# A change to a kernel

A Trainium2 kernel in raw Bass. Each change is traced through the code before it is run; then its result is given, and at the end why.

## The inputs

From the reference program:

~~~python
kernel_name = 'mk_xattn_ffn_d1_seqx_r4_4917d7'
~~~

The reference program's inputs, by name, type and shape:

~~~text
x: float32 [16, 256, 256]
ctx_768: float32 [16, 256, 192]
L0_xattn_w_q: float32 [256, 1024]
L0_xattn_w_k: float32 [192, 1024]
L0_xattn_w_v: float32 [192, 1024]
L0_xattn_w_o: float32 [1024, 256]
L0_xattn_b_o: float32 [256]
L0_ffn_router_w: float32 [256, 8]
L0_ffn_router_b: float32 [8]
L0_ffn_w1: float32 [8, 256, 1024]
L0_ffn_b1: float32 [8, 1024]
L0_ffn_w2: float32 [8, 1024, 256]
L0_ffn_b2: float32 [8, 256]
~~~

## The kernel

This version passes the check below. Parts that the changes do not touch are left out, as marked.

~~~python
from contextlib import ExitStack
import concourse.bass as bass
from concourse import mybir
F32 = mybir.dt.float32
F32R = mybir.dt.float32r
BF16 = mybir.dt.bfloat16
I32 = mybir.dt.int32
ALU = mybir.AluOpType
ACT = mybir.ActivationFunctionType
AX = mybir.AxisListType
P = 128
B, S, D = 16, 256, 256
CD = 192
HD = 64
INNER = 1024
PAIRS = INNER // P
ST = S // P
DC = D // P
NE, HID = 8, 1024
HC = HID // P
N = B * S
CAP = -(-N * 5 // (NE * 4))
ET = CAP // P
# ... lines 24 to 27 left out
ROW = D + 1 + NE
HALF = CAP // 2
PERIODS = B * PAIRS // 2
PER_B = PAIRS // 2
UNITS = 4
XRING = 4
TURNS = -(-ET // 2)
# ... lines 35 to 39 left out
def timeline():
    def steps(names, n):
        return [(name, n) for name in names.split()]
    xt, q, k = "xt xt_hi xt_lo", "q q_hi q_lo", "k k_hi k_lo"
    half = ("inv0 norm0 norm1", "inv1 norm2 norm3")
# ... lines 45 to 48 left out
    out += [*steps("q q_hi", 1), ("vsplit", 0), ("ctx", 1), *steps("scores max0 max1 exp0", 0), ("q_lo", 1),
            *steps("max2 max3", 0), ("split_hi", 4), *steps(k, 1), ("exp1", 0), ("split_lo", 4),
            *steps("exp2 exp3 v v_sb", 0), ("split_hi", 5), *steps(half[0], 0)]
    for m in range(1, PERIODS - 2):
# ... lines 53 to 59 left out
        out += steps("max2 max3", m)
        out += [("slot", b - 3)] if r == 2 and 3 <= b else []
        out += steps(pv, m - 2) if m >= 2 else []
        if r == 3 and 2 <= b:
            out += [("logits", b - 2)]
        if r == 3 and 2 <= b:
            out += [("exp2", m), ("bias", b - 2)]
        if r == 1 and 2 <= b:
# ... lines 68 to 75 stand in the diff
        if r == 0 and b + 1 < B:
            out += [("ctx", b + 1)]
        out += {1: [("vsplit", 1)], 2: [("ln1", 1), ("constants", 0)], 3: [("residual", 0), ("residual", 1)],
                4: [("vsplit", 2)], 5: [("vsplit", 3)]}.get(m, [])
        if 3 <= b:
            out += {0: steps("gate_exp gate compare", b - 3), 3: steps("pick scatter", b - 3)}.get(r, [])
        if r == 1 and 2 <= b:
            out += [("ln2", b - 2)]
        if r == 3 and b + 2 < B:
            out += [("ln1", b + 2), ("residual", b + 2)]
        out += [*(steps("turn2 copy2", m - 1) if r != 3 else []), ("v_sb", m)]
        if r == (1 if b else 2) and b + 1 < B:
            out += steps(xt, b + 1)
        if r == 2 and 2 <= b:
# ... lines 90 to 95 stand in the diff
            out += [("o", ST * (b - 2) + 1)]
        out += steps("turn3 copy3", m - 1)
        if r == 1 and 3 <= b:
            out += [("pos", b - 3)]
    c, d, e, m, z = B - 3, B - 2, B - 1, PERIODS - 2, PERIODS - 1
    o0, o1 = ST * e, ST * e + 1
    out += [("scores", m), ("pv", m - 2), ("q", z), ("turn0", m - 1), ("k", z), ("x2t", c), ("turn1", m - 1), ("v", m),
# ... lines 103 to 126 stand in the diff
    n = w.shape[1] // (WSPLITS // 2)
    return w[:, cut * n:(cut + 1) * n, :]
TIMELINE = timeline()
WORK_BANKS = 3
TURN_BANK = (4, 0, 1, 4)
APART = {("x2t", B - 2): 2, ("logits", B - 2): 3, ("pos", B - 2): 4, ("logits", B - 1): 4}
GATHER = ((2, 3), (0, 1))
UP_BANK = (6, 2)
# ... lines 135 to 140 left out
def build(nc, x, ctxt, wq, wk, wv, wo, bo, rw, rb, w1, b1, w2, b2, out):
    es = ExitStack()
    with es:
        sems = {}
        def sem(name):
            if name not in sems:
                sems[name] = es.enter_context(nc.semaphore("s_" + name))
            return sems[name]
        def sb(stack, name, shape, dt=F32):
            return stack.enter_context(nc.sbuf_tensor(name, [P, *shape], dt))
        psum = es.enter_context(nc.psum_tensor("psum", [P, 8, 512], F32))
# ... lines 152 to 181 left out
        row = sb(rest, "row", [3, ST, ROW])
# ... lines 183 to 201 left out
        logit, lshift, lexp, gates = (sb(rest, n, [ST, NE]) for n in ("logit", "lshift", "lexp", "gates"))
        lmax, lsum, linv = (sb(rest, n, [ST]) for n in ("lmax", "lsum", "linv"))
        above, equal = (sb(rest, n, [ST, NE, NE]) for n in ("above", "equal"))
        rank, slot, valid, lowkey, highkey = (sb(rest, n, [ST, NE])
                                              for n in ("rank", "slot", "valid", "lowkey", "highkey"))
        chosen = sb(rest, "chosen", [ST, NE], BF16)
        before = sb(rest, "before", [NE], BF16)
        pick, same = (sb(rest, n, [2, ST]) for n in ("pick", "same"))
# ... lines 210 to 214 left out
        w1h, w1l, w2h, w2l = [], [], [], []
# ... lines 216 to 222 left out
        bufh, bufl = (sb(late, n, [2, DC, CAP], F32R) for n in ("bufh", "bufl"))
# ... lines 224 to 228 left out
        spread_hi = [xth[:, h, :, :] for h in range(2)]
        spread_lo = [xtl[:, h, :, :] for h in range(2)]
        onehot = [[flat(a[:, :, :, :])[:, 0:CAP] for a in pair] for pair in ((qh, ql), (kh, kl))]
        numbers_i, numbers = v[:, 0, 0, 0:CAP].bitcast(I32), v[:, 0, 1, 0:CAP]
# ... lines 233 to 262 left out
        def _(sp):
# ... lines 264 to 270 left out
                    sp.wait_ge(sem("ctx"), b - 1)
# ... lines 272 to 314 left out
            sp.dma_start(out_rows[N:N + CAP, :].rearrange("(s p) w -> p s w", p=P),
                         blank[:, :, 0:D]).then_inc(sem("spare_clear"), 16)
            def load_w(e):
                if e >= 1:
                    sp.wait_ge(sem("wsplit_hi"), WSPLITS * e)
                    sp.wait_ge(sem("wsplit_lo"), WSPLITS * e)
                sp.dma_start(w1r[:, :, :], w1[e].rearrange("(k p) n -> p k n", p=P)).then_inc(sem("w1_in"), 16)
                sp.dma_start(w2r[:, :, :], w2[e].rearrange("(k p) n -> p k n", p=P)).then_inc(sem("w2_in"), 16)
# ... lines 323 to 332 left out
            def load_base():
                for r in range(3):
                    sp.wait_ge(sem(f"scatter{r}"), 16 * 2 * ST * ((B - r) // 3))
                sp.wait_ge(sem("turn"), UNITS * (PERIODS - 1))
                sp.dma_start(base_rows, table[0:CAP, 0:D].rearrange("(s p) w -> p s w", p=P))\
                  .then_inc(sem("base_in"), 16)
            for b in range(B):
# ... lines 340 to 342 left out
                if b + XRING < B:
                    load_x(b + XRING)
                sp.dma_start(out_rows[b * S:(b + 1) * S, :].rearrange("(t p) d -> p t d", p=P),
                             x2[:, b % 2, :, :]).then_inc(sem(f"x2_out{b % 2}"), 16)
                if b == B - 3:
                    sp.wait_ge(sem("q"), PERIODS)
# ... lines 349 to 360 stand in the diff
                if e + 1 < NE:
                    load_rows(e + 1)
            sp.wait_ge(sem("added"), 16 * ET * NE)
        @block.gpsimd
        def _(pool):
            done = [0]
            def link(ins):
                done[0] += 1
                ins.then_inc(sem("pool"), 1)
                pool.wait_ge(sem("pool"), done[0])
            def link_as(name, ins):
                ins.then_inc(sem(name), 1)
                told[name] = told.get(name, 0) + 1
                pool.wait_ge(sem(name), told[name])
# ... lines 375 to 379 left out
            def ctx(b):
# ... lines 381 to 389 left out
                link_as("ctx", pool.tensor_tensor(c0l[:, p, :], c0[:, p, :], c0h[:, p, :].bitcast(F32),
                                                  ALU.subtract))
            def inverse_root(which, n):
                if which == "ln2" and n == B - 1:
                    pool.wait_ge(sem("stat"), ST)
# ... lines 395 to 405 left out
            def vsplit(w):
# ... lines 407 to 409 left out
                pool.tensor_tensor(rest_, whole, head.bitcast(F32), ALU.subtract).then_inc(sem("vsplit"), 1)
            def split_w(piece):
                part, cut = divmod(piece, WSPLITS // 2)
                pool.wait_ge(sem("wsplit_hi"), piece + 1)
                pool.tensor_tensor(w_piece((w1l, w2l)[part][0], cut), w_piece((w1r, w2r)[part], cut),
                                   w_piece((w1h, w2h)[part][0], cut).bitcast(F32), ALU.subtract)\
                    .then_inc(sem("wsplit_lo"), 1)
            def residual(b):
# ... lines 418 to 420 left out
                    link_as("residual", pool.tensor_tensor(xin[:, b % XRING, t, :], xin[:, b % XRING, t, :],
                                                           bo_all[:, :], ALU.add))
            def constants():
# ... lines 424 to 429 left out
                link(pool.affine_select(out=lower[:, :, :], in_=lower[:, :, :], compare_op=ALU.is_gt, fill=0.0,
                                        base=0, pattern=[[1, NE], [-1, NE]], channel_multiplier=0))
                link(pool.iota(slot0i[:, :], pattern=[[CAP, NE]], base=-1, channel_multiplier=0))
                link(pool.iota(dumpi[:, :], pattern=[[P, ET]], base=N, channel_multiplier=1))
                link(pool.iota(toki[:, :], pattern=[[P, ST]], base=0, channel_multiplier=1))
                link(pool.tensor_copy(slot0[:, :], slot0i[:, :]))
                link(pool.tensor_copy(tok[:, :], toki[:, :]))
                link(pool.memset(blank[:, :, :], 0.0))
# ... lines 438 to 450 stand in the diff
                if b == B - 2:
                    pool.wait_ge(sem("base_in"), 16)
                pool.wait_ge(sem("picks"), b + 1)
                for k in range(2):
                    for t in range(ST):
                        pool.indirect_dma_start(
                            out=table, out_offset=bass.IndirectOffsetOnAxis(ap=picki[:, b % 3, k, t:t + 1], axis=0),
                            in_=row[:, b % 3, t, :], in_offset=None, bounds_check=NE * CAP - 1,
# ... lines 459 to 466 stand in the diff
                if stage == "scatter":
                    moving.append(n)
                if stage == "ctx":
                    ctx(n)
                if stage in ("ln1_root", "ln2_root"):
                    inverse_root(stage[:3], n)
                if stage == "vsplit":
                    vsplit(n)
                if stage == "constants":
# ... lines 476 to 483 stand in the diff
                    slots(n)
                if stage == "w_lo":
                    split_w(n)
            all_stored(pool)
            for e in range(NE):
# ... lines 489 to 491 left out
                for s in range(ET):
                    pool.wait_ge(sem("y"), ET * e + s + 1)
                    pool.indirect_dma_start(
                        out=out_rows, out_offset=bass.IndirectOffsetOnAxis(ap=rowi[:, e % 2, s:s + 1], axis=0),
                        in_=y[:, e % 2, s, :], in_offset=None, bounds_check=N + CAP - 1, oob_is_err=True,
                        compute_op=ALU.add).then_inc(sem("added"), 16)
        @block.tensor
        def _(pe):
            work = {w: n for n, w in enumerate(WORKS)}
            def bank(stage, n):
                if (stage, n) in APART:
                    pe.wait_ge(sem("exp"), UNITS * PERIODS)
                    pe.wait_ge(sem("probt"), UNITS * PERIODS - 1)
# ... lines 505 to 510 left out
            def products(dst, terms):
                for j, (lhs, rhs) in enumerate(terms):
                    mm = pe.matmul(dst, lhs, rhs, start=(j == 0), stop=(j == len(terms) - 1))
                return mm
# ... lines 515 to 517 left out
            def xt(b):
                dst = bank("xt", b)
# ... lines 520 to 524 left out
                mm.then_inc(sem("xt"), 1)
# ... lines 526 to 538 left out
                pe.wait_ge(sem("ctx"), b + 1)
# ... lines 540 to 551 left out
                pe.wait_ge(sem("ctx"), b + 1)
                if n in (0, 2):
                    pe.wait_ge(sem("vsplit"), 1 if n == 0 else 2)
# ... lines 555 to 558 left out
            def scores(m):
                pe.wait_ge(sem("q_lo"), m + 1)
                pe.wait_ge(sem("k_lo"), m + 1)
                terms = ((qh, kh), (qh, kl), (ql, kh))
                if m >= 2:
                    pe.wait_ge(sem("probt"), UNITS * (m - 2) + 3)
                for cc in range(2):
                    if m >= 1:
                        pe.wait_ge(sem("exp"), UNITS * (m - 1) + 2 * (cc + 1))
                    for qb in range(ST):
                        cols = slice(qb * P, (qb + 1) * P)
                        for j, (a, w) in enumerate(terms):
                            for h in range(2):
                                r = slice(h * HD, (h + 1) * HD)
                                mm = pe.matmul(psum[:, 2 * cc + h, qb * S:(qb + 1) * S], a[r, m % 2, cc, cols],
                                               w[r, m % 2, cc, :], start=(j == 0), stop=(j == len(terms) - 1))
                                if qb == ST - 1 and j == len(terms) - 1:
                                    mm.then_inc(sem("scores"), 1)
            def turn(m, u):
                if u == 0 and m >= 1:
                    pe.wait_ge(sem("probt"), UNITS * m)
                if u in (1, 2) and m + 1 < PERIODS:
                    pe.wait_ge(sem("exp"), UNITS * (m + 1) + u)
                if u == 3:
                    pe.wait_ge(sem("probt"), UNITS * m + 1)
                pe.wait_ge(sem("norm"), UNITS * m + u + 1)
                for qb in range(ST):
                    for kb in range(ST):
                        mm = pe.transpose(psum[:, TURN_BANK[u], kb * S + qb * P:kb * S + (qb + 1) * P],
                                          prob[:, m % 2, u, qb, kb * P:(kb + 1) * P], ident[:, :])
                mm.then_inc(sem("turn"), 1)
            def pv(m):
                b, c = divmod(2 * m, PAIRS)
                dst = bank("pv", m)
                pe.wait_ge(sem("v_sb"), 4 * b + (2 if c < PAIRS // 2 else 4))
                pe.wait_ge(sem("probt"), UNITS * (m + 1))
                for cc in range(2):
                    for kb in range(ST):
                        for h in range(2):
                            cols = slice((2 * (c + cc) + h) * HD, (2 * (c + cc) + h + 1) * HD)
                            mm = pe.matmul(dst[h * HD:(h + 1) * HD, cc * S:(cc + 1) * S], v[:, b % 2, kb, cols],
                                           probt[:, m % 2, 2 * cc + h, kb, :], start=(kb == 0), stop=(kb == ST - 1))
                mm.then_inc(sem("pv"), 1)
            def o(n, chunks=range(PAIRS)):
                b, t = divmod(n, ST)
# ... lines 604 to 615 stand in the diff
                if chunks[-1] == PAIRS - 1:
                    mm.then_inc(sem("o"), 1)
            def o_most(n):
                o(n, range(PAIRS - 2))
            def o_(n):
                o(n, range(PAIRS - 2, PAIRS) if n >= ST * (B - 1) else range(PAIRS))
            def x2t_(b):
                dst = bank("x2t", b)
                pe.wait_ge(sem("ln2"), b + 1)
                for k in range(DC):
                    for t in range(ST):
                        mm = pe.transpose(dst[:, k * S + t * P:k * S + (t + 1) * P],
                                          row[:, b % 3, t, k * P:(k + 1) * P], ident[:, :])
                mm.then_inc(sem("x2t"), 1)
            def logits_of(dst, t):
                for k in range(DC):
                    for h in range(2):
                        r = slice(h * HD, (h + 1) * HD)
                        mm = pe.matmul(dst[r, t * NE:(t + 1) * NE], x2t[:, k, t * P + h * HD:t * P + (h + 1) * HD],
                                       rwt[:, k, :], start=(k == 0), stop=(k == DC - 1))
                return mm
            def logits(b):
                dst = bank("logits", b)
                pe.wait_ge(sem("x2t_sb"), b + 1)
                for t in range(ST):
                    mm = logits_of(dst, t)
                mm.then_inc(sem("logits"), 1)
            def x2t_part(n):
                b, t = divmod(n, ST)
                pe.wait_ge(sem("centered"), t + 1)
                pe.wait_ge(sem("probt"), UNITS * PERIODS - 1)
                for k in range(DC):
                    mm = pe.transpose(psum[:, t, k * P:(k + 1) * P], row[:, b % 3, t, k * P:(k + 1) * P], ident[:, :])
                mm.then_inc(sem("x2t_part"), 1)
            def logits_part(n):
                b, t = divmod(n, ST)
                dst = bank("logits", b) if t == 0 else psum[:, APART["logits", b], :]
                pe.wait_ge(sem("x2t_part_sb"), t + 1)
                pe.wait_ge(sem("slots"), b)
                mm = logits_of(dst, t)
                if t == ST - 1:
# ... lines 657 to 666 stand in the diff
                            lo, hi = max(s * P, half * HALF), min((s + 1) * P, (half + 1) * HALF)
# ... lines 668 to 683 stand in the diff
            def pos(b):
                dst = bank("pos", b)
                pe.wait_ge(sem("chosen"), b + 1)
                products(dst[:, 0:NE], [(upto[:, :], chosen[:, 0, :]), (ones[:, :], before[:, :])])
                products(dst[:, NE:2 * NE], [(upto[:, :], chosen[:, 1, :]), (ones[:, :], chosen[:, 0, :]),
                                             (ones[:, :], before[:, :])]).then_inc(sem("pos"), 1)
            pe.wait_ge(sem("ident"), 1)
            steps = dict(warm=warm, xt=xt, q=q, k=k, v=v_, scores=scores, pv=pv, o=o_, o_most=o_most, x2t=x2t_, logits=logits, pos=pos,
                         x2t_part=x2t_part, logits_part=logits_part, base=base, spread=spread,
# ... lines 693 to 697 left out
            def turn_rows(e, u):
                rows_ready(pe, e)
                at = TURNS * (e - 1) + u
                pe.wait_ge(sem("buf_lo"), max(2, at + 1))
                for s in range(2 * u, min(2 * u + 2, ET)):
                    for kk in range(DC):
                        col = (s - 2 * u) * D + kk * P
                        mm = pe.transpose(psum[:, at % 2, col:col + P],
                                          rows[:, e % 2, s, kk * P:(kk + 1) * P], ident[:, :])
# ... lines 707 to 713 stand in the diff
                    if at >= 2:
# ... lines 715 to 726 stand in the diff
            def down(e):
                r = e % 2
                pe.wait_ge(sem("wsplit_lo"), WSPLITS * (e + 1))
                for s in range(ET):
                    at = ET * e + s
# ... lines 732 to 734 left out
                    dst = psum[:, 4 + at % 2, 0:D]
                    for j in range(HC):
                        if s == 0:
                            pe.wait_ge(sem("hid_lo"), HC * e + j + 1)
                        for m, (a, w) in enumerate(((hidh, w2h[r]), (hidh, w2l[r]), (hidl, w2h[r]))):
                            mm = pe.matmul(dst, a[:, j, ss], w[:, j, :], start=(j == 0 and m == 0),
                                           stop=(j == HC - 1 and m == 2))
                    mm.then_inc(sem("down"), 1)
# ... lines 743 to 748 left out
        def _(act):
# ... lines 750 to 754 left out
            def split(w):
                act.wait_ge(sem(f"w_in{w}"), 48 if SPLITS[w][0] in (1, 2) else 16)
                whole, head, _ = pieces(w)
# ... lines 758 to 782 left out
                    act.wait_ge(sem("vsplit"), 2)
# ... lines 784 to 786 left out
            def exps(m, u):
                act.wait_ge(sem("max"), UNITS * m + u + 1)
                if m == 1 and u == 0:
                    act.wait_ge(sem("vsplit"), 1)
                if m >= 2:
                    act.wait_ge(sem("turn"), UNITS * (m - 2) + u + 1)
# ... lines 793 to 796 left out
                last.then_inc(sem("exp"), 1)
            def turn(m, u):
                act.wait_ge(sem("turn"), UNITS * m + u + 1)
# ... lines 800 to 805 left out
            def pv(m):
                b, c = divmod(2 * m, PAIRS)
                act.wait_ge(sem("pv"), m + 1)
                if m == PER_B:
                    act.wait_ge(sem("vsplit"), 4)
                if b >= 2:
                    act.wait_ge(sem("o"), ST * (b - 1))
                copy(ah[:, b % 2, c:c + 2, :], work_bank("pv", m).rearrange("p (c s) -> p c s", c=2))\
                    .then_inc(sem("a_hi"), 1)
            def x2t_(b):
# ... lines 816 to 818 left out
                copy(x2t[:, :, :], work_bank("x2t", b).rearrange("p (k s) -> p k s", k=DC))\
                    .then_inc(sem("x2t_sb"), 1)
            def x2t_part(n):
                b, t = divmod(n, ST)
                act.wait_ge(sem("x2t_part"), t + 1)
                act.wait_ge(sem("logits"), b)
                copy(x2t[:, :, t * P:(t + 1) * P], psum[:, t, 0:DC * P].rearrange("p (k s) -> p k s", k=DC))                    .then_inc(sem("x2t_part_sb"), 1)
            def scale(b):
                act.wait_ge(sem("ln2_rstd"), b + 1)
                act.wait_ge(sem("x2t_part"), ST)
                for t in range(ST):
                    last = act.activation(row[:, b % 3, t, 0:D], row[:, b % 3, t, 0:D], ACT.Copy,
                                          scale=rstd["ln2"][:, t:t + 1])
                last.then_inc(sem("ln2"), 1)
            def row_hi(b):
                act.wait_ge(sem("ln2"), b + 1)
                act.wait_ge(sem("q"), PERIODS)
                copy(spread_hi[b - (B - 2)], row[:, b % 3, :, 0:D]).then_inc(sem("row_hi"), 1)
# ... lines 837 to 842 stand in the diff
                    act.wait_ge(sem(("k", "v")[part]), (PERIODS, 4 * B)[part])
                act.wait_ge(sem(("w1_in", "w2_in")[part]), 16 * (e + 1))
                if e >= 2:
                    act.wait_ge(sem("down"), ET * (e - 1))
                if e == 1 and piece == 0:
                    act.wait_ge(sem("slots"), B)
                    all_scattered(act)
                    all_stored(act)
# ... lines 851 to 857 stand in the diff
                         copy2=lambda m: turn(m, 2), copy3=lambda m: turn(m, 3))
            for stage, n in TIMELINE:
                if stage in steps:
                    steps[stage](n)
            def gathered(half):
                act.wait_ge(sem("spread"), half + 1)
                for kk in range(DC):
                    last = copy(bufh[:, 0, kk, half * HALF:(half + 1) * HALF], psum[:, GATHER[half][kk], 0:HALF])
                last.then_inc(sem("buf_hi"), 1)
            def turn_rows(e, u):
# ... lines 868 to 872 left out
                for kk in range(DC):
                    last = copy(bufh[:, e % 2, kk, s0 * P:s1 * P].rearrange("p (s c) -> p s c", c=P),
                                src[:, kk, 0:s1 - s0, :])
                last.then_inc(sem("buf_hi"), 1)
# ... lines 877 to 879 left out
            for e in range(NE):
                for j in range(HC):
# ... lines 882 to 885 left out
                    act.activation(hid[:, at % 2, :].rearrange("p (a s) -> p a s", a=2),
                                   psum[:, UP_BANK[at % 2]:UP_BANK[at % 2] + 2, 0:HALF], ACT.Gelu,
                                   bias=b1t[:, e, j:j + 1]).then_inc(sem("gelu"), 1)
# ... lines 889 to 896 left out
        def _(dve):
            done = [0]
            def link(ins):
                done[0] += 1
                ins.then_inc(sem("dve"), 1)
                dve.wait_ge(sem("dve"), done[0])
# ... lines 903 to 906 left out
            def rest_of(dst, whole, head):
                return dve.tensor_tensor(dst, whole, head.bitcast(F32), ALU.subtract)
# ... lines 909 to 942 left out
                   .then_inc(sem("q_lo"), 1)
# ... lines 944 to 946 left out
                        kh[:, n % 2, :, :]).then_inc(sem("k_lo"), 1)
# ... lines 948 to 963 left out
                dve.wait_ge(sem("a_hi"), m + 1)
# ... lines 965 to 968 left out
                        ah[:, b % 2, c:c + 2, :]).then_inc(sem("a_lo"), 1)
# ... lines 970 to 973 left out
                    dve.wait_ge(sem("residual"), ST * (b + 1))
# ... lines 975 to 986 left out
                dve.bn_aggr(mean_var["ln2"][:, t, :], stats[:, t, :]).then_inc(sem("stat"), 1)
            def center(n):
                b, t = divmod(n, ST)
                dve.wait_ge(sem("stat"), t + 1)
                dve.wait_ge(sem(f"scatter{b % 3}"), 16 * 2 * ST * (b // 3))
                dve.tensor_scalar(row[:, b % 3, t, 0:D], x2[:, b % 2, t, :], mean_var["ln2"][:, t, 0:1], None,
                                  ALU.subtract).then_inc(sem("centered"), 1)
# ... lines 994 to 997 left out
            def bias(b):
# ... lines 999 to 1001 left out
                if b == B - 1:
                    dve.wait_ge(sem("ln2_rstd"), B)
# ... lines 1004 to 1006 left out
                    last.then_inc(sem("biased"), 1)
                    return
                dve.tensor_tensor(logit[:, :, :], work_bank("logits", b)[:, 0:ST * NE]
                                  .rearrange("p (t e) -> p t e", t=ST),
                                  rb_all[:, :].unsqueeze(1).to_broadcast([P, ST, NE]), ALU.add)\
                   .then_inc(sem("biased"), 1)
            def shift(b):
                dve.wait_ge(sem("biased"), b + 1)
                link(dve.tensor_reduce(lmax[:, :], logit[:, :, :], AX.X, ALU.max))
                dve.tensor_tensor(lshift[:, :, :], logit[:, :, :], lmax[:, :].unsqueeze(2).to_broadcast([P, ST, NE]),
                                  ALU.subtract).then_inc(sem("shifted"), 1)
            def gate(b):
                dve.wait_ge(sem("gate_exp"), b + 1)
                link(dve.tensor_reduce(lsum[:, :], lexp[:, :, :], AX.X, ALU.add))
                link(dve.reciprocal(linv[:, :], lsum[:, :]))
                dve.tensor_tensor(gates[:, :, :], lexp[:, :, :],
                                  linv[:, :].unsqueeze(2).to_broadcast([P, ST, NE]), ALU.mult)\
                   .then_inc(sem("gates"), 1)
            def compare(b):
                dve.wait_ge(sem("biased"), b + 1)
# ... lines 1027 to 1029 left out
                for t in range(ST):
                    dve.tensor_tensor(above[:, t], other[:, t], own[:, t], ALU.is_gt)
                    last = dve.tensor_tensor(equal[:, t], other[:, t], own[:, t], ALU.is_equal)
                last.then_inc(sem("compared"), 1)
            def rank_(b):
                shape = [P, ST, NE, NE]
                dve.wait_ge(sem("compared"), b + 1)
                link(dve.tensor_tensor(equal[:, :, :, :], equal[:, :, :, :],
                                       lower[:, :, :].unsqueeze(1).to_broadcast(shape), ALU.mult))
                link(dve.tensor_tensor(above[:, :, :, :], above[:, :, :, :], equal[:, :, :, :], ALU.add))
                link(dve.tensor_reduce(rank[:, :, :], above[:, :, :, :], AX.X, ALU.add))
# ... lines 1041 to 1053 stand in the diff
                dve.wait_ge(sem("high"), at + 1)
# ... lines 1055 to 1067 stand in the diff
                if b < B - 2:
                    last = dve.scalar_tensor_tensor(highkey[:, :, :], slot[:, :, :], 1.0, valid[:, :, :], ALU.add,
                                                    ALU.mult)
                last.then_inc(sem("keys"), 1)
            def pick_(b):
                dve.wait_ge(sem("keys"), b + 1)
# ... lines 1074 to 1080 stand in the diff
                link(dve.scalar_tensor_tensor(pick[:, 1, :], same[:, 0, :], BIG, pick[:, 1, :], ALU.mult, ALU.add))
                dve.tensor_copy(picki[:, b % 3, :, :], pick[:, :, :]).then_inc(sem("picks"), 1)
# ... lines 1083 to 1088 stand in the diff
                         max2=lambda m: maxima(m, 2), max3=lambda m: maxima(m, 3), a_lo=pv, x2add=o,
                         inv0=lambda m: inverse(m, 0), inv1=lambda m: inverse(m, 1),
# ... lines 1091 to 1097 stand in the diff
            def gathered(half):
                dve.wait_ge(sem("buf_hi"), half + 1)
                for kk in range(DC):
                    part = lambda a: a[:, 0, kk, half * HALF:(half + 1) * HALF]
                    last = rest_of(part(bufl), psum[:, GATHER[half][kk], 0:HALF], part(bufh))
                last.then_inc(sem("buf_lo"), 1)
            def turn_rows(e, u):
                at, s0, s1 = TURNS * (e - 1) + u, 2 * u, min(2 * u + 2, ET)
                dve.wait_ge(sem("buf_hi"), 2 + at + 1)
                src = psum[:, at % 2, :].rearrange("p (s k c) -> p k s c", k=DC, c=P)
                for kk in range(DC):
                    part = lambda a: a[:, e % 2, kk, s0 * P:s1 * P].rearrange("p (s c) -> p s c", c=P)
                    last = rest_of(part(bufl), src[:, kk, 0:s1 - s0, :], part(bufh))
                last.then_inc(sem("buf_lo"), 1)
# ... lines 1112 to 1116 left out
            def split_hid(at):
# ... lines 1118 to 1123 left out
                rest_of(hidl[:, j, :], hid[:, at % 2, :], hidh[:, j, :]).then_inc(sem("hid_lo"), 1)
            def weigh(e, s):
                dve.wait_ge(sem("down"), ET * e + s + 1)
                if e >= 2 and s == 0:
                    dve.wait_ge(sem("added"), 16 * ET * (e - 1))
                link(dve.tensor_tensor(y[:, e % 2, s, :], psum[:, 4 + (ET * e + s) % 2, 0:D], b2_all[:, e, :], ALU.add))
                dve.tensor_scalar(y[:, e % 2, s, :], y[:, e % 2, s, :], rows[:, e % 2, s, GATE + e:GATE + e + 1],
# ... lines 1131 to 1136 stand in the diff
                    split_hid(HC * e + j)
                    if 1 <= e < NE - 1 and j in TURN_AFTER:
                        turn_rows(e + 1, TURN_AFTER.index(j))
                row_numbers(e)
                if e == 0:
                    dve.wait_ge(sem("b2_in"), 16)
# ... lines 1143 to 1171 left out
~~~

## The check

Each version is built for the chip and then run in the instruction-level simulator with its race detector on. The run must end, and the outputs must be finite and agree with the reference within bounds. A version can fail by a data race, a semaphore race, a deadlock, NaN or inf, wrong values, a read of memory that it has not written, or a refusal by the build. The simulator fills memory that was never written with NaN and refuses most reads of bytes that still belong to an earlier tile. The race detector takes semaphore waits and drains, with what follows from them, as order. Queue order serves between TensorE's matmuls and transposes, except in the row-tile case below; on another engine it does not order a compute instruction's write after an earlier compute instruction's read, whatever the distance. It also counts as data races, when nothing orders them, two engines on one PSUM bank and 32-partition quadrant, reads included; two matmuls from different row tiles of one tiling mode into one bank and quadrant; and two Pool instructions in which different Q7 cores both read or both write the same 16 partitions, the cores being counted from each operand's start partition. A wait on an engine's compute instruction covers its earlier compute instructions. Most reads of SBUF or PSUM bytes last written under another tensor's name are refused, padding included.

## Change 1, to the kernel above

~~~diff
--- before.py
+++ after.py
@@ -68,8 +68,8 @@
             out += steps(q, m + 1) + steps(half[1], m - 1) + steps("ln2_stats ln2_root", b - 2)
         else:
             out += steps(half[1], m - 1) + (steps("ln1_stats ln1_root", 1) if m == 1 else []) + steps(q, m + 1)
-        if 3 <= b:
-            out += {0: [("shift", b - 3)], 2: [("keys", b - 3)]}.get(r, [])
+        if r == 0 and 3 <= b:
+            out += [("shift", b - 3)]
         out += steps("turn0 copy0", m - 1) + ([] if r == 3 and 2 <= b else [("exp2", m)]) + steps(k, m + 1)
         out += steps(half[0], m)
         out += steps("turn1 copy1", m - 1) + (steps("turn2 copy2", m - 1) if r == 3 else []) + steps("exp3 v", m)
@@ -90,6 +90,8 @@
             out += steps("x2t x2t_sb", b - 2)
         if r == 2 and b + 2 < B:
             out += steps("ln1_stats ln1_root", b + 2)
+        if r == 2 and 3 <= b:
+            out += [("keys", b - 3)]
         if r == 2 and 1 <= b:
             out += steps("o x2add", ST * (b - 1))
         if r == 0 and 2 <= b:
@@ -103,24 +105,26 @@
             ("turn2", m - 1), ("o", ST * d), ("turn3", m - 1), ("scores", z), ("pv", m - 1), ("logits", c),
             *steps("turn0 turn1 turn2 turn3", m), ("v", z), ("o", ST * d + 1), ("pos", c), *steps("turn0 turn1", z),
             ("pv", m), *steps("turn2 turn3", z), ("o_most", o0), ("x2t", d), ("pv", z), ("logits", d), ("o_most", o1),
-            ("pos", d), ("o", o0), ("o", o1), ("x2t_part", o0), ("x2t_part", o1), ("logits_part", o0),
-            ("logits_part", o1), ("base", 0), ("spread", 0), ("pos", e), ("spread", 1), ("spread", 2), ("spread", 3)]
+            ("o", o0), ("o", o1), ("pos", d), ("x2t_part", o0), ("x2t_part", o1), ("logits_part", o0),
+            ("logits_part", o1), ("spread", 0), ("spread", 1), ("pos", e), ("base", 0), ("spread", 2), ("spread", 3)]
     out += [*steps("exp0 exp1", m), ("a_hi", m - 2), ("q_hi", z), ("copy0", m - 1), ("exp2", m), ("k_hi", z),
             ("x2t_sb", c), ("copy1", m - 1), ("exp3", m), ("copy2", m - 1), ("v_sb", m), ("w_hi", 0), ("w_hi", 1),
             ("copy3", m - 1), *steps("exp0 exp1", z), ("a_hi", m - 1), ("copy0", m), ("exp2", z), ("copy1", m),
-            ("exp3", z), *steps("copy2 copy3", m), ("gate_exp", c), ("v_sb", z), *steps("copy0 copy1", z), ("a_hi", m),
-            *steps("copy2 copy3", z), ("w_hi", 2), ("x2t_sb", d), ("row_hi", d), ("a_hi", z), ("w_hi", 3),
-            ("gate_exp", d), ("x2t_part_sb", o0), ("x2t_part_sb", o1), ("scale", e), ("row_hi", e), ("gate_exp", e)]
-    out += [*steps("max0 max1 max2 max3", m), ("slot", c - 1), ("a_lo", m - 2), *steps(half[1], m - 1), ("q_lo", z),
-            ("keys", c - 1), ("k_lo", z), *steps(half[0], m), ("pick", c - 1), *steps(half[1], m), ("x2add", ST * d),
+            ("exp3", z), *steps("copy2 copy3", m), ("gate_exp", c), ("v_sb", z), ("w_hi", 2), *steps("copy0 copy1", z),
+            ("w_hi", 3), ("a_hi", m), *steps("copy2 copy3", z), ("x2t_sb", d), ("row_hi", d), ("a_hi", z),
+            ("gate_exp", d), ("x2t_part_sb", o0), ("x2t_part_sb", o1), ("scale", e), ("row_hi", e), ("gate_exp", e),
+            ("gelu_table", 0)]
+    out += [*steps("max0 max1 max2 max3", m), ("slot", c - 1), ("a_lo", m - 2), ("q_lo", z), *steps(half[1], m - 1),
+            ("k_lo", z), *steps(half[0], m), *steps("keys pick", c - 1), *steps(half[1], m), ("x2add", ST * d),
             *steps("max0 max1 max2 max3", z), ("a_lo", m - 1), *steps("bias shift", c), *steps(half[0], z),
-            *steps("compare rank", c), *steps(half[1], z), ("slot", c), ("gate", c), ("x2add", ST * d + 1),
-            ("ln2_stats", d), *steps("keys pick", c), ("a_lo", m), ("ln2", d), ("w_rest", 0), ("w_rest", 1), ("a_lo", z),
-            *steps("bias compare shift rank slot high onehot gate", d), ("x2add", o0), ("stat", o0),
-            ("x2add", o1), ("stat", o1), ("center", o0), ("center", o1), *steps("keys pick", d),
-            *steps("bias compare rank shift slot high onehot gate keys", e)]
-    out += [("iota", 0), ("scatter", c - 1), ("ln2_root", d), ("scatter", c), ("row_lo", d), ("ln2_root", e),
-            ("row_lo", e), ("scatter", d), ("scatter", e), ("w_lo", 2), ("w_lo", 3)]
+            *steps("compare rank", c), *steps(half[1], z), ("x2add", ST * d + 1), ("ln2_stats", d),
+            *steps("slot gate keys pick", c), ("a_lo", m), ("ln2", d), ("w_rest", 2), ("w_rest", 3), ("row_lo", d),
+            *steps("bias compare", d), ("a_lo", z), *steps("rank shift", d), ("x2add", o0), ("stat", o0),
+            ("x2add", o1), ("stat", o1), ("center", o0), ("center", o1), *steps("slot high onehot carry", d),
+            *steps("bias compare rank", e), *steps("gate keys", d), *steps("row_lo slot high onehot shift", e),
+            ("pick", d)]
+    out += [("iota", 0), ("scatter", c - 1), ("w_lo", 0), ("w_lo", 1), ("ln2_root", d), ("scatter", c),
+            ("ln2_root", e), ("scatter", d), ("scatter", e)]
     assert len(set(out)) == len(out)
     return out
 def w_piece(w, cut):
@@ -349,12 +353,12 @@
                     load_w(0)
                 if b == B - 2:
                     load_base()
+            load_w(1)
             all_scattered(sp)
             all_stored(sp)
             load_rows(0)
             sp.dma_start(b2_all[:, :, :], b2.partition_broadcast(P)).then_inc(sem("b2_in"), 16)
             load_rows(1)
-            load_w(1)
             load_rows(2)
             for e in range(2, NE):
                 load_w(e)
@@ -438,13 +442,9 @@
                 link_as("blank", pool.tensor_copy(blank[:, :, ID], dumpi[:, :]))
             def iota():
                 pool.wait_ge(sem("pv"), PERIODS - PER_B)
+                pool.wait_ge(sem("max"), UNITS * (PERIODS - 2) + 1)
                 link(pool.iota(numbers_i, pattern=[[1, CAP]], base=1, channel_multiplier=0))
                 link_as("iota", pool.tensor_copy(numbers, numbers_i))
-            def row_lo(b):
-                at = b - (B - 2)
-                pool.wait_ge(sem("row_hi"), at + 1)
-                link_as("row_lo", pool.tensor_tensor(spread_lo[at], row[:, b % 3, :, 0:D], spread_hi[at].bitcast(F32),
-                                                     ALU.subtract))
             def slots(b):
                 if b == 0:
                     pool.wait_ge(sem("table_clear"), 16 * NE)
@@ -459,8 +459,8 @@
                             oob_is_err=False).then_inc(sem(f"scatter{b % 3}"), 16)
             moving = []
             for stage, n in TIMELINE:
-                if moving and stage in ("ctx", "ln1_root", "ln2_root", "vsplit", "constants", "residual", "w_lo", "iota",
-                                        "row_lo"):
+                if moving and (stage in ("ctx", "ln1_root", "vsplit", "constants", "residual", "w_lo", "iota")
+                               or stage == "ln2_root" and n < B - 1):
                     for b in moving:
                         pool.wait_ge(sem(f"scatter{b % 3}"), 16 * 2 * ST * (b // 3 + 1))
                     moving.clear()
@@ -476,8 +476,6 @@
                     constants()
                 if stage == "iota":
                     iota()
-                if stage == "row_lo":
-                    row_lo(n)
                 if stage == "residual":
                     residual(n)
                 if stage == "scatter":
@@ -604,12 +602,12 @@
                 dst = bank("o", n) if chunks[0] == 0 else psum[:, 5 + work["o", n] % WORK_BANKS, :]
                 tt = slice(t * P, (t + 1) * P)
                 if chunks[0] == 0:
-                    pe.wait_ge(sem("a_lo"), PER_B * (b + 1) - 1)
+                    pe.wait_ge(sem("a_lo"), PER_B * (b + 1) - 2)
                 if n == 0:
                     pe.wait_ge(sem("vsplit"), 4)
                 for c in chunks:
-                    if c == PAIRS - 2:
-                        pe.wait_ge(sem("a_lo"), PER_B * (b + 1))
+                    if c in (PAIRS - 4, PAIRS - 2):
+                        pe.wait_ge(sem("a_lo"), PER_B * b + c // 2 + 1)
                     for j, (a, w) in enumerate(((ah, woh), (ah, wol), (al, woh))):
                         mm = pe.matmul(dst[:, 0:D], a[:, b % 2, c, tt], w[:, c, :], start=(c == 0 and j == 0),
                                        stop=(c == PAIRS - 1 and j == 2))
@@ -657,10 +655,6 @@
                     mm.then_inc(sem("logits"), 1)
             def base(_):
                 pe.wait_ge(sem("base_in"), 16)
-                pe.wait_ge(sem("x2t_sb"), B - 1)
-                pe.wait_ge(sem("biased"), B - 1)
-                pe.wait_ge(sem("slots"), B - 1)
-                pe.wait_ge(sem("x2t_part_sb"), ST)
                 for half in range(2):
                     for kk in range(DC):
                         for s in range(ET):
@@ -668,16 +662,22 @@
                             if lo < hi:
                                 pe.matmul(psum[:, GATHER[half][kk], lo - half * HALF:hi - half * HALF],
                                           base_rows[:, s, kk * P:(kk + 1) * P], ident[:, lo - s * P:hi - s * P],
-                                          start=(lo == half * HALF), stop=False)
+                                          start=False, stop=False)
             def spread(n):
                 at, half = divmod(n, 2)
                 pe.wait_ge(sem("onehot"), at + 1)
                 pe.wait_ge(sem("row_lo"), at + 1)
+                if n == 0:
+                    pe.wait_ge(sem("x2t_sb"), B - 1)
+                    pe.wait_ge(sem("biased"), B - 1)
+                if n == 1:
+                    pe.wait_ge(sem("x2t_part_sb"), ST)
                 for kk in range(DC):
                     for t in range(ST):
                         for j, a in enumerate((spread_hi[at], spread_lo[at])):
                             mm = pe.matmul(psum[:, GATHER[half][kk], 0:HALF], a[:, t, kk * P:(kk + 1) * P],
-                                           onehot[at][t][:, half * HALF:(half + 1) * HALF], start=False,
+                                           onehot[at][t][:, half * HALF:(half + 1) * HALF],
+                                           start=(at == 0 and t == 0 and j == 0),
                                            stop=(at == 1 and t == ST - 1 and j == 1))
                 if at == 1:
                     mm.then_inc(sem("spread"), 1)
@@ -707,7 +707,10 @@
                 mm.then_inc(sem("turn_rows"), 1)
             def up(e):
                 r = e % 2
-                pe.wait_ge(sem("buf_lo"), 2 + TURNS * e if e else 1)
+                if e == 0:
+                    pe.wait_ge(sem("buf_hi"), 1)
+                else:
+                    pe.wait_ge(sem("buf_lo"), 2 + TURNS * e)
                 pe.wait_ge(sem("wsplit_lo"), WSPLITS * e + WSPLITS // 2)
                 for j in range(HC):
                     at = HC * e + j
@@ -715,12 +718,16 @@
                         pe.wait_ge(sem("gelu"), at - 1)
                     cols = slice(j * P, (j + 1) * P)
                     for half in range(2):
+                        if at == 0 and half == 1:
+                            pe.wait_ge(sem("buf_hi"), 2)
                         hs = slice(half * HALF, (half + 1) * HALF)
-                        if at == 0 and half == 1:
-                            pe.wait_ge(sem("buf_lo"), 2)
-                        mm = products(psum[:, UP_BANK[at % 2] + half, 0:HALF],
-                                      [(w[:, kk, cols], a[:, r, kk, hs]) for kk in range(DC)
-                                       for w, a in ((w1h[r], bufh), (w1h[r], bufl), (w1l[r], bufh))])
+                        terms = [(w[:, kk, cols], a[:, r, kk, hs])
+                                 for w, a in ((w1h[r], bufh), (w1l[r], bufh), (w1h[r], bufl)) for kk in range(DC)]
+                        dst = psum[:, UP_BANK[at % 2] + half, 0:HALF]
+                        for n, (lhs, rhs) in enumerate(terms):
+                            if at == 0 and n == 2 * DC:
+                                pe.wait_ge(sem("buf_lo"), half + 1)
+                            mm = pe.matmul(dst, lhs, rhs, start=(n == 0), stop=(n == len(terms) - 1))
                     mm.then_inc(sem("up"), 1)
                     if 1 <= e < NE - 1 and j in TURN_AFTER:
                         turn_rows(e + 1, TURN_AFTER.index(j))
@@ -837,6 +844,8 @@
             def gate(b):
                 act.wait_ge(sem("shifted"), b + 1)
                 act.activation(lexp[:, :, :], lshift[:, :, :], ACT.Exp).then_inc(sem("gate_exp"), 1)
+            def gelu_table(_):
+                act.activation(lshift[:, :, :], lshift[:, :, :], ACT.Gelu)
             def split_w(e, piece):
                 r, part, cut = e % 2, *divmod(piece, WSPLITS // 2)
                 if e == 0:
@@ -851,7 +860,7 @@
                 copy(w_piece((w1h, w2h)[part][r], cut), w_piece((w1r, w2r)[part], cut))\
                     .then_inc(sem("wsplit_hi"), 1)
             steps = dict(split_hi=split, xt_hi=xt, q_hi=q, k_hi=k, v_sb=v_, a_hi=pv, x2t_sb=x2t_, gate_exp=gate,
-                         x2t_part_sb=x2t_part, scale=scale, row_hi=row_hi,
+                         x2t_part_sb=x2t_part, scale=scale, row_hi=row_hi, gelu_table=gelu_table,
                          w_hi=lambda piece: split_w(0, piece),
                          exp0=lambda m: exps(m, 0), exp1=lambda m: exps(m, 1), exp2=lambda m: exps(m, 2),
                          exp3=lambda m: exps(m, 3), copy0=lambda m: turn(m, 0), copy1=lambda m: turn(m, 1),
@@ -1041,13 +1050,17 @@
                 dve.tensor_scalar(chosen[:, :, :], rank[:, :, :], 2.0, None, ALU.is_lt).then_inc(sem("chosen"), 1)
             def slot_(b):
                 dve.wait_ge(sem("pos"), b + 1)
+                if b == B - 1:
+                    dve.wait_ge(sem("keys"), b)
                 count = work_bank("pos", b)[:, 0:ST * NE].rearrange("p (t e) -> p t e", t=ST)
                 dve.tensor_tensor(slot[:, :, :], count, slot0[:, :].unsqueeze(1).to_broadcast([P, ST, NE]), ALU.add)
                 dve.scalar_tensor_tensor(valid[:, :, :], count, float(CAP), chosen[:, :, :], ALU.is_le, ALU.mult)\
                    .then_inc(sem("slots"), 1)
+            def high_of(b):
+                return rank[:, :, :] if b == B - 1 else highkey[:, :, :]
             def high(b):
                 dve.wait_ge(sem("slots"), b + 1)
-                dve.scalar_tensor_tensor(highkey[:, :, :], slot[:, :, :], 1.0, valid[:, :, :], ALU.add, ALU.mult)\
+                dve.scalar_tensor_tensor(high_of(b), slot[:, :, :], 1.0, valid[:, :, :], ALU.add, ALU.mult)\
                    .then_inc(sem("high"), 1)
             def onehot_(b):
                 at = b - (B - 2)
@@ -1055,13 +1068,20 @@
                 dve.wait_ge(sem("scores"), UNITS * PERIODS)
                 dve.wait_ge(sem("iota"), 1)
                 for t in range(ST):
-                    last = dve.tensor_scalar(onehot[at][t], numbers, highkey[:, t, 0:1], None, ALU.is_equal)
+                    last = dve.tensor_scalar(onehot[at][t], numbers, high_of(b)[:, t, 0:1], None, ALU.is_equal)
                 last.then_inc(sem("onehot"), 1)
+            def carry(b):
+                for t in range(ST):
+                    link(dve.tensor_tensor(before[:, :], before[:, :], chosen[:, t, :], ALU.add))
+            def row_lo(b):
+                at = b - (B - 2)
+                dve.wait_ge(sem("row_hi"), at + 1)
+                rest_of(spread_lo[at], row[:, b % 3, :, 0:D], spread_hi[at]).then_inc(sem("row_lo"), 1)
             def keys(b):
                 dve.wait_ge(sem("slots"), b + 1)
                 dve.wait_ge(sem("gates"), b + 1)
-                for t in range(ST if b + 1 < B else 0):
-                    link(dve.tensor_tensor(before[:, :], before[:, :], chosen[:, t, :], ALU.add))
+                if b < B - 2:
+                    carry(b)
                 dve.tensor_tensor(row[:, b % 3, :, GATE:ROW], gates[:, :, :], valid[:, :, :], ALU.mult)
                 dve.tensor_scalar(row[:, b % 3, :, ID], tok[:, :], float(b * S), None, ALU.add)
                 last = dve.scalar_tensor_tensor(lowkey[:, :, :], slot[:, :, :], -BIG, valid[:, :, :], ALU.add, ALU.mult)
@@ -1074,7 +1094,7 @@
                 if b >= 3:
                     dve.wait_ge(sem(f"scatter{b % 3}"), 16 * 2 * ST * (b // 3))
                 dve.tensor_reduce(pick[:, 0, :], lowkey[:, :, :], AX.X, ALU.min)
-                link(dve.tensor_reduce(pick[:, 1, :], highkey[:, :, :], AX.X, ALU.max))
+                link(dve.tensor_reduce(pick[:, 1, :], high_of(b), AX.X, ALU.max))
                 dve.tensor_scalar(pick[:, 0, :], pick[:, 0, :], BIG, None, ALU.add)
                 link(dve.tensor_scalar(pick[:, 1, :], pick[:, 1, :], -1.0, None, ALU.add))
                 link(dve.tensor_tensor(same[:, 0, :], pick[:, 1, :], pick[:, 0, :], ALU.is_le))
@@ -1083,6 +1103,8 @@
             def split_w(e, piece):
                 r, part, cut = e % 2, *divmod(piece, WSPLITS // 2)
                 dve.wait_ge(sem("wsplit_hi"), WSPLITS * e + piece + 1)
+                if e == 0:
+                    dve.wait_ge(sem("wsplit_lo"), piece)
                 rest_of(w_piece((w1l, w2l)[part][r], cut), w_piece((w1r, w2r)[part], cut),
                         w_piece((w1h, w2h)[part][r], cut)).then_inc(sem("wsplit_lo"), 1)
             steps = dict(split_lo=split, ln1=ln1, xt_lo=xt, w_rest=lambda piece: split_w(0, piece), q_lo=q, k_lo=k, max0=lambda m: maxima(m, 0), max1=lambda m: maxima(m, 1),
@@ -1091,7 +1113,7 @@
                          norm0=lambda m: norm(m, 0), norm1=lambda m: norm(m, 1), norm2=lambda m: norm(m, 2),
                          norm3=lambda m: norm(m, 3),
                          ln1_stats=ln1_stats, ln2_stats=ln2_stats, ln2=ln2, bias=bias, shift=shift, gate=gate, compare=compare,
-                         high=high, onehot=onehot_, stat=stat, center=center, rank=rank_, slot=slot_, keys=keys, pick=pick_)
+                         high=high, onehot=onehot_, carry=carry, row_lo=row_lo, stat=stat, center=center, rank=rank_, slot=slot_, keys=keys, pick=pick_)
             for stage, n in TIMELINE:
                 if stage in steps:
                     steps[stage](n)
@@ -1131,6 +1153,8 @@
                                   None, ALU.mult).then_inc(sem("y"), 1)
             for half in range(2):
                 gathered(half)
+            gate(B - 1)
+            keys(B - 1)
             pick_(B - 1)
             for e in range(NE):
                 for j in range(HC):
~~~

### Trace

1. The hunks in order.
- Steady timeline: `keys` for b-3 moves from early in r == 2 to after `x2t x2t_sb`.
- Tail lists: PE moves `pos d` after both `o`, and `base` after `spread 0`, `spread 1` and `pos e`. ACT gains `gelu_table`. DVE is reordered, gains `carry` and `row_lo`, and takes w_rest 2 and 3. Pool takes w_lo 0 and 1 and loses `row_lo`.
- SP: `load_w(1)` moves ahead of `all_scattered(sp)`.
- Pool: `iota` waits on `max`, and the `moving` test excludes `ln2_root` e.
- PE `o`: `a_lo` thresholds. `base`/`spread`: waits and start flags on banks 0 to 3. `up`: term order and `buf_hi`/`buf_lo` waits.
- ACT: `gelu_table` reads and writes `lshift`.
- DVE: `slot_` waits on `keys`, `high_of(B-1)` is `rank`, `carry` is split out, `split_w` waits on `wsplit_lo`, and `gate`, `keys`, `pick_` of B-1 run after `gathered`.

2. Steady `keys`. Is `chosen` or `slot` overwritten before the later `keys`? With r = 2, slot b-3 comes earlier in the same period, and pick b-3 in r = 3 waits on `keys`. The rank line of the steady part is left out, but compare b-3 sits at r = 0, so the next block's compare is at least two periods after `keys`. Nothing printed conflicts.

3. `o` thresholds. PAIRS = 8 and PER_B = 4. Chunks 0 to 3 come from the first two periods of a block: `PER_B * (b + 1) - 2` = 4b+2. At c = 4 the wait is 4b+2+1 = 4b+3, and at c = 6 it is 4b+4. For b = 15 these are 62, 63 and 64. `o_most` runs chunks 0 to 5 and so needs 63, which DVE gives with a_lo 62, placed before `ln2 d`. That closes.

4. `wsplit_lo`. Pool adds 1 and 2. DVE piece 2 waits `wsplit_lo` >= 2 and piece 3 waits >= 3, so values 1 to 4 each have one source. `load_w(1)` waits for 4 on hi and lo (four w_hi pieces are in the list), so every reader of `w1r` and `w2r` has finished. Nothing feeding those pieces comes after it on SP.

5. Accumulation flags. `spread 0` writes banks 2 and 3 over 0:HALF with `start=(at == 0 and t == 0 and j == 0)`; `spread 1` does so on banks 0 and 1. Both precede `base`. The Trainium skill's PSUM page says that a matmul without the first flag adds where the bit is set, and the spreads set it over every column `base` writes. So `start=False` in `base` adds correctly, and `spread 2` and `spread 3` end the sums.

6. Removed bank waits. `x2t d` sits in bank 2 and `logits d` in bank 3: `spread 0` waits `x2t_sb` 15 and `biased` 15. Banks 0 and 1 held `x2t_part`: `spread 1` waits `x2t_part_sb` 2. `pos d` in bank 4 was covered for `base` by `slots`, but `base` does not touch bank 4, and `logits_part` keeps `pe.wait_ge(sem("slots"), b)` with b = 15. No bank is left exposed.

7. `rank` as high key. Does `high(e)` overwrite `rank` while `chosen` is still being computed from it? `slot_` e waits `pos` 16, and PE `pos e` waits `chosen` 16, the increment of that reading instruction. So it is ordered. `slot` and `valid` of d are read by `keys d`, whose last instruction increments `keys` to 15; `slot_` e waits `keys` 15. `highkey` d remains intact for `pick d`.

8. `carry d` reads `chosen` and updates `before`, linked, ahead of `rank e`. `pos d` had finished reading `before`, since `slot d` waited on it. `pos e` waits `chosen` 16, after the linked carries. For c = 13, `b < B - 2` holds and `keys` carries.

9. `row_lo` on DVE waits `row_hi`, which ACT issues after waiting on `ln2` and `q` PERIODS. Both operands and the old readers of `xtl` are thereby covered. All operands are in SBUF and legal for DVE.

10. Can the tail lock? PE `pos d` needs `chosen` 15, from `rank d` before `x2add o0`; the two `o` precede it. DVE `slot d` then gets `pos d`. ACT `gate_exp d` needs `shift d`, which precedes `slot d`. Pool `ln2_root e` needs `stat`, with `scatter c` directly before it. `scale e` and `row_hi e` follow, then DVE `row_lo e`. `slot e` needs `pos e`, after `spread 1`, whose `onehot` 1 and `row_lo` 1 are done. `base` needs `base_in`, whose SP waits name scatters up to 13 and `turn` 252. No cycle shows in the printed lines.

11. `logit` and `lshift` across blocks. `bias e` writes `logit` after `shift d` read it: ACT waits `shifted` 15 in `gate_exp d` before `x2t_part_sb`, on which `logits e` depends. `shift e` writes `lshift` after `gate d` has waited `gate_exp` 15. So DVE's write over ACT's read of block d is ordered.

12. The new ACT instruction. Block e runs `act.activation(lexp[:, :, :], lshift[:, :, :], ACT.Exp).then_inc(sem("gate_exp"), 1)`. The next timeline entry on ACT runs `act.activation(lshift[:, :, :], lshift[:, :, :], ACT.Gelu)`. The Exp reads all ST*NE = 16 columns of `lshift` on 128 partitions; the Gelu writes those same bytes. Is there a wait between them? `gate` waits `shifted` 16 before the Exp and nothing after it; `gelu_table` contains no wait, and `("gate_exp", e), ("gelu_table", 0)` are adjacent. The Exp's own signal that it has read its input is `gate_exp` 16, which DVE waits on in the post-loop `gate(B - 1)`; ACT never does.

13. Does ACT's queue order close it? The Trainium skill calls that queue strict FIFO, but the check states that, outside TensorE, queue order does not order a compute instruction's write after an earlier compute instruction's read, whatever the distance. The Gelu's write of `lshift` therefore stands unordered against the Exp's read. Its own read is safe, since `shifted` 16 was already waited on. No later instruction uses its result.

14. Remaining places. In `up`, at = 0 needs `buf_hi` 1 and 2, then `buf_lo` 1 and 2 before the low terms; at = 1 enters banks 2 and 3 only after `buf_lo` 2, so DVE has read all four. Post-loop `gate(B-1)` writes `gates` after DVE waited `keys` 15, and `pick_` reads the intact `rank`.

15. Weighing. The write-after-read on `lshift` by two adjacent ACT instructions is present on every schedule, and no printed line orders it. The semaphores, accumulation flags and tail order trace clean; work-bank waits are in left-out lines. The forecast is a data race reported on `lshift` between `gate_exp` of block 15 and `gelu_table`.

Verdict before the run: it fails with a data race (chance of passing: 9 in 100).

### Result

The version passed the check. It also gave the right result on a Trainium2 chip.

## Why change 1 passed

A near version failed with a data race:

~~~text
RaceCondition: Single-core race (core 0)
WRITE(slot) without proper synchronization with prior op READ(slot) which is DVE instruction #1777, but this WRITE is only synchronized with DVE instructions through #1774.
Prior Instruction I-17433 : DVE TensorScalarPtr out=[dt.float32@lowkey_set:[[16, 128], [1, 16]]] in=[dt.float32@slot_set:[[16, 128], [1, 16]], -65536, dt.float32@valid_set:[[16, 128], [1, 16]]] op0=AluOpType.add reverse0=False op1=AluOpType.mult reverse1=False apply_transpose=False is_tensor_scalar_addr=False is_scalar_tensor_tensor=True is_tensor_tensor_scan=False negate_second_output=False  update:S[s_keys]++1
[cut]
~~~

From that version to this one:

~~~diff
--- before.py
+++ after.py
@@ -1051,4 +1051,6 @@
             def slot_(b):
                 dve.wait_ge(sem("pos"), b + 1)
+                if b == B - 1:
+                    dve.wait_ge(sem("keys"), b)
                 count = work_bank("pos", b)[:, 0:ST * NE].rearrange("p (t e) -> p t e", t=ST)
                 dve.tensor_tensor(slot[:, :, :], count, slot0[:, :].unsqueeze(1).to_broadcast([P, ST, NE]), ALU.add)
~~~

The easiest break was the reuse of `slot` and `valid` in the tail. DVE now runs `*steps("gate keys", d)` and then `*steps("row_lo slot high onehot shift", e)`. `keys` for block 14 ends by reading `slot` and `valid` into `lowkey`, and `slot_` for block 15 rewrites both.

The near version lacks `if b == B - 1:` / `dve.wait_ge(sem("keys"), b)`. Its message names that pair: a write of `slot` against the `lowkey` read, #1777, which updates `s_keys`, with order reaching only #1774. #1774 is likely the last multiply of `gate`, which `keys` waits for through `gates`. For b = 15 the added wait asks for 15, the increment on that read.

The deciding rule is the check's, and the message agrees: outside TensorE, queue order does not order a compute instruction's write after an earlier compute instruction's read.

The in-place Gelu on `lshift` was not reported. No run shows the reason. Nothing printed reads `lshift` after the Gelu.

The trace in hindsight. Step 15 went wrong: "The forecast is a data race reported on `lshift` between `gate_exp` of block 15 and `gelu_table`." It took it as certain that the detector reports this pair. Why the detector did not report the pair is not shown, so the step deserved doubt rather than certainty.

Step 7 was right and closed the true risk: `slot_` e waits `keys` 15, the increment on the last read of `slot` and `valid` by `keys d`.

To carry over. When a reordering puts a new write of a reused buffer soon after its last reader on the same DVE queue, find the wait on that reader's own increment or on that of a later DVE compute instruction before the write, or an explicit drain.
